# Gated cross-attention block followed by a routed mixture of experts

A Trainium2 kernel in raw Bass, and a series of changes to it. Each change is traced through the code, then its result is given.

Each engine runs its own program, and the named semaphores in `S` together with the load semaphores order them. The tensor engine folds the key weights head by head and passes the jobs listed in `RING_JOBS` through a ring of four PSUM banks. The scalar and vector engines evacuate those banks; for the split jobs the scalar engine writes a rounded high part and the vector engine the remainder. Softmax runs per pair of batches on the vector and scalar engines, and the result goes through a first residual, a second normalisation and a router into 16 experts, two of them shared. Hidden tiles cycle through eight slots, their split parts through four, and the last expert's sums are added in two column halves before the store.

## The inputs

The reference program's inputs, by name, type and shape:

~~~text
x: float32 [8, 56, 128]
ctx_1024: float32 [8, 1500, 128]
g_xattn: float32 [1]
g_ffn: float32 [1]
L0_xattn_w_q: float32 [128, 1024]
L0_xattn_w_k: float32 [128, 1024]
L0_xattn_w_v: float32 [128, 1024]
L0_xattn_w_o: float32 [1024, 128]
L0_ffn_router_w: float32 [128, 14]
L0_ffn_rms_w: float32 [14, 128]
L0_ffn_w1: float32 [14, 128, 256]
L0_ffn_w2: float32 [14, 256, 128]
L0_ffn_rms_w_s: float32 [2, 128]
L0_ffn_w1_s: float32 [2, 128, 256]
L0_ffn_w2_s: float32 [2, 256, 128]
~~~

## The kernel

This version passes the check below. Parts that the changes do not touch are left out, as marked.

~~~python
from contextlib import ExitStack
import concourse.bass as bass
from concourse import mybir
FP32 = mybir.dt.float32
FP32R = mybir.dt.float32r
BF16 = mybir.dt.bfloat16
INT32 = mybir.dt.int32
ACT = mybir.ActivationFunctionType
ALU = mybir.AluOpType
AX = mybir.AxisListType
B, Q, D = 8, 56, 128
KEYS = 1500
HEADS, HEAD = 16, 64
INNER = HEADS * HEAD
ROUTED, SHARED, HIDDEN = 14, 2, 256
EXPERTS = ROUTED + SHARED
TOKENS = B * Q
P = 128
PAIRS = B // 2
ROWS = 2 * Q
SLOT = 64
BANK = 512
KC = 12
KP = KEYS // KC
CHUNKS = INNER // P
GROUPS = HEADS // 4
SCALE = HEAD ** -0.5
MASKED = -10000.0
LN_EPS = 1e-5
RMS_EPS = 1.1920929e-07
GATE_EPS = 1e-9
MASK_FACTOR = 25.0
SCORE_LIMIT = 4900.0
CTX_COLS = KEYS * D // P
GUARD_LIMIT = SCORE_LIMIT ** 2 / (2 * SCALE ** 2 * D * P)
def head_of(group, i):
    return 8 * (group // 2) + 2 * i + group % 2
RING_JOBS = (
    ["A0", "A1"] + [f"K{s}" for s in range(4)] + ["A2", "A3"]
    + [f"K{s}" for s in range(4, 8)] + ["xnT"] + [f"K{s}" for s in range(8, HEADS)]
    + [f"M{g}" for g in range(GROUPS)]
)
# ... lines 43 to 45 left out
RING_BANKS = 4
WARM_PRODUCTS = 38
SPLIT_PRODUCTS = 4
LAST_PRODUCTS = 6
FIRST_PRODUCTS = 6
FOLD_PRODUCTS = 10
WHOLE = [0, 1, 2, EXPERTS - 1]
PARTED = [e for e in range(EXPERTS) if e not in WHOLE]
FULL_SLOTS = 8
PART_SLOTS = 4
SPREAD = 3
GATE_GROUPS = [(3, 4), (4, 5), (5, 7), (7, ROUTED)]
GATE_ROWS = 32
CTX_SLOTS = 4
AHEAD = 6
G_HEAD_STEPS = 4
G_BATCH_STEPS = 1 + HEADS * G_HEAD_STEPS
DVE_MIX = f"C{PAIRS - 1}.0.1"
SPLIT_JOBS = [j for j in RING_JOBS if j[0] in "AP"]
ACT_JOBS = [j for j in RING_JOBS if j in SPLIT_JOBS or (j[0] == "C" and j != DVE_MIX)
            or j in ("K15", "M0", "M1") or (j[0] == "K" and int(j[1:]) % 2 == 0)]
DVE_JOBS = [j for j in RING_JOBS if j in SPLIT_JOBS or j not in ACT_JOBS]
STACK = SLOT + Q
def build(nc, A, out):
    ctx = ExitStack()
    with ctx:
        def sb(name, shape, dt=FP32):
            return ctx.enter_context(nc.sbuf_tensor(name, shape, dt))
        def pb(name, shape, dt=FP32):
            return ctx.enter_context(nc.psum_tensor(name, shape, dt))
        def sem(name):
            return ctx.enter_context(nc.semaphore(name))
# ... lines 78 to 84 left out
        M = wkq_space[:, :].rearrange("p (h d) -> p h d", h=HEADS)
# ... lines 86 to 101 left out
        probs = sb("probs", [P, 2, HEADS, SLOT])
        probs_hi_space, probs_lo_space = (sb(n, [P, HEADS // 2 * ROWS], FP32R)
                                          for n in ("probs_hi", "probs_lo"))
        probs_hi, probs_lo = (space[0:STACK, :].rearrange("p (c n) -> p c n", c=HEADS // 2)
                              for space in (probs_hi_space, probs_lo_space))
        mixT = sb("mixT", [P, HEADS, ROWS])
        square_junk = sb("square_junk", [P, CTX_COLS], BF16)
        ident = sb("ident", [P, P])
        mask = sb("mask", [P, Q], BF16)
        ident_mask = sb("ident_mask", [P, P], BF16)
        causal_all = sb("causal_all", [Q, KC, 5])
        row_max = sb("row_max", [P, HEADS])
        row_sum = sb("row_sum", [P, HEADS])
        row_inv = sb("row_inv", [P, HEADS])
        ln_stats = sb("ln_stats", [ROWS, PAIRS, 6])
        ln_mv = sb("ln_mv", [ROWS, PAIRS, 2])
        ln_var = sb("ln_var", [ROWS, PAIRS])
        ln_rstd = sb("ln_rstd", [ROWS, PAIRS])
        minus_half = sb("minus_half", [ROWS, PAIRS])
        columns = sb("columns", [P, EXPERTS + ROUTED + 2])
        rms_cols = columns[:, 0:EXPERTS]
        router_w = columns[:, EXPERTS:EXPERTS + ROUTED]
        gate_col = columns[:, EXPERTS + ROUTED:EXPERTS + ROUTED + 2]
        tanh_col = sb("tanh_col", [P, 2])
        guard_parts = sb("guard_parts", [P, GROUPS + B])
# ... lines 127 to 140 left out
        def first_weights(e):
            if e < SHARED or e in (6, 7):
                stage, place = stage_pair, e % 2
            elif e < 6:
                stage, place = first_stages[0], e - SHARED
            else:
                stage, place = first_stages[e // 4 - 1], e % 4
            return stage[:, place * HIDDEN:(place + 1) * HIDDEN]
        def second_weights(e):
            stage, place = second_stages[PARTED.index(e) // 4], PARTED.index(e) % 4
            return stage[:, place * HIDDEN:(place + 1) * HIDDEN]
# ... lines 152 to 180 left out
        gates = sb("gates", [ROWS, PAIRS, 2 * GATE_ROWS])
        def lay(space, at, rows, n):
            return space[0:rows, at:at + n]
        x1T = xnT[:, :, :].rearrange("p b q -> p (b q)")[:, 0:TOKENS]
# ... lines 185 to 201 left out
        def parts(space, n):
            return [space[:, s * 2 * TOKENS:(s + 1) * 2 * TOKENS].rearrange("p (c n) -> p c n", c=2)
                    for s in range(n)]
# ... lines 205 to 209 left out
        def hidden(e):
            return hidden_slots[:, e % FULL_SLOTS, :, :]
        def hidden_part(slots, e):
            return slots[PARTED.index(e) % PART_SLOTS]
        g_max = sb("g_max", [Q, 1])
        g_sum = sb("g_sum", [Q, 1])
        g_inv = sb("g_inv", [Q, 1])
        gates_dram = nc.dram_tensor("gates_dram", [ROUTED, TOKENS], FP32, kind="Internal").ap()
        g_attn_dram = nc.dram_tensor("g_attn_dram", [TOKENS, D], FP32, kind="Internal").ap()
        ring = pb("ring", [P, RING_BANKS, BANK])
        score_ps = pb("score_ps", [P, 2, BANK])
        attn_ps = pb("attn_ps", [P, BANK])
        misc_ps = pb("misc_ps", [P, BANK])
        guard_rows = score_ps[0:1, 1, 0:2 * P]
        first_tiles = (PAIRS - 1) * ROWS
        h_parts = [(range(PAIRS - 1), slice(0, first_tiles), misc_ps),
                   ([PAIRS - 1], slice(first_tiles, TOKENS), attn_ps)]
        def logit_col(t):
            return first_tiles + t * ROUTED
        last_sums = [ring[:, n, 0:TOKENS // 2] for n in range(2)]
        out_sums = score_ps[:, 0, 0:TOKENS]
        gatesT_ps = score_ps[0:2 * GATE_ROWS, 1, 0:TOKENS]
        gate_banks = [misc_ps[:, 0:TOKENS], attn_ps[:, 0:TOKENS], score_ps[:, 1, 0:TOKENS]]
        x1T_ps = score_ps[:, 1, 0:TOKENS]
        halves = [slice(0, TOKENS // 2), slice(TOKENS // 2, TOKENS)]
        names = """wvo_loaded x_loaded ctx_head_loaded ctx_headT_loaded columns_loaded
            w1_shared_loaded w1_pair_loaded w2_shared_loaded w2_whole_loaded g_ctx_loaded
            ctx_headT_hi_ready ctx_headT_lo_ready
            ident_zero ident_ready causal_zero causal_slots causal_ready slots_zero moe_consts_ready
            ring_filled act_drained dve_drained vector_steps
            ln1_var_ready ln1_rstd_ready xn_ready tanh_ready
            scores_ready shifted_ready exp_ready probs_ready attn_done x1_ready
            squares_done guard_max_ready guard_rows_ready guard_ready
            probs_zero ctx_hi_ready ctx_lo_ready
            warm_ready table_loaded h_base_ready h_scale_ready g_h_scale_ready g_h_ready g_moment_steps
            g_hT_filled g_hT_hi_ready g_hT_ready ratio_square_ready
            ratio_ready h_ready hT_filled hT_ready hT_full_ready hT_hi_ready
            logits_filled logits_ready router_exp_ready
            w1_full_ready w1_hi_ready w1_scaled_ready w2_shared_scaled w2_hi_ready w2_split_ready
# ... lines 249 to 251 left out
            expert_done half_done result_ready stored
            g_batch_ready g_ctxT_filled g_ctxT_ready g_A_ready
            g_key_filled g_key_ready g_score_filled g_max_ready g_exp_ready g_prob_ready
            g_probT_filled g_probT_ready g_mix_filled g_mix_ready g_out_filled g_vector_steps
            g_stored g_loaded g_x1_ready""".split()
        S = {n: sem(n) for n in names}
        wkq_loaded = [sem(f"wkq_loaded{n}") for n in range(2)]
        ctx_loaded = [sem(f"ctx_loaded{n}") for n in range(B // 2)]
        w1_loaded = [sem(f"w1_loaded{n}") for n in range(3)]
        w2_loaded = [sem(f"w2_loaded{n}") for n in range(3)]
        gates_loaded = [sem(f"gates_loaded{n}") for n in range(len(GATE_GROUPS))]
        def bank_of(job):
            return RING_JOBS.index(job) % RING_BANKS
        def evacuated(job):
            if job in DVE_JOBS:
                return S["dve_drained"], DVE_JOBS.index(job) + 1
            return S["act_drained"], ACT_JOBS.index(job) + 1
        def wait_bank_free(pe, job):
            n = RING_JOBS.index(job)
            if n >= RING_BANKS:
                pe.wait_ge(*evacuated(RING_JOBS[n - RING_BANKS]))
        def wait_filled(eng, job):
            eng.wait_ge(S["ring_filled"], RING_JOBS.index(job) + 1)
        def bank(job, cols=BANK, rows=P):
            return ring[0:rows, bank_of(job), 0:cols]
        def evacuation(job):
            kind = job.rstrip("0123456789.")
            if kind == "xnT":
                return [xnT[:, :, 0:Q]], bank(job, TOKENS).rearrange("p (b q) -> p b q", b=B)
            if kind in "AM":
                g = int(job[1:])
                return ([dst[:, 4 * g:4 * g + 4, :] for dst in {"A": (A_hi, A_lo), "M": (M,)}[kind]],
                        bank(job).rearrange("p (c d) -> p c d", c=4))
            if kind == "K":
                return [keyproj[:, int(job[1:]), :]], bank(job, B * Q)
            if kind == "P":
                g = int(job.split(".")[1])
                src = bank(job, rows=STACK).rearrange("p (c b s) -> p c b s", c=4, b=2)[:, :, :, 0:Q]
                return [dst[:, 4 * g:4 * g + 4, :].rearrange("p c (b q) -> p c b q", b=2)
                        for dst in (probs_hi, probs_lo)], src
            bb, odd = int(job.split(".")[1]), int(job.split(".")[2])
            return ([mixT[:, :, :].rearrange("p (c o) n -> p c o n", o=2)[:, :, odd, bb * Q:bb * Q + Q]],
                    bank(job, 8 * Q).rearrange("p (c q) -> p c q", c=8))
        block = ctx.enter_context(nc.Block())
        @block.sync
        def _(sp):
            def context(n):
                batches = slice(2 * n, 2 * n + 2)
                slots = slice(2 * n % CTX_SLOTS, 2 * n % CTX_SLOTS + 2)
                if 2 * n >= CTX_SLOTS:
                    sp.wait_ge(S["squares_done"], GROUPS + 2 * n + 2 - CTX_SLOTS)
                sp.dma_start(ctx_all[:, slots, :],
                             A["ctx_1024"][batches, :, :].rearrange("b k d -> b (k d)")
                             .rearrange("b (p c) -> p b c", p=P)).then_inc(ctx_loaded[n], 16)
            sp.dma_start(wkq[:, 0, :, :, :], A["wkq"][:, 0, :, :, :]).then_inc(wkq_loaded[0], 16)
            sp.dma_start(ctx_headT[:, :], A["ctx_headT"]).then_inc(S["ctx_headT_loaded"], 16)
            sp.dma_start(x_rows[:, :, :], A["x_rows"]).then_inc(S["x_loaded"], 16)
            sp.dma_start(wkq[:, 1, :, :, :], A["wkq"][:, 1, :, :, :]).then_inc(wkq_loaded[1], 16)
            sp.dma_start(columns[:, :], A["columns"]).then_inc(S["columns_loaded"], 16)
            sp.dma_start(ctx_head[:, :, :], A["ctx_head"]).then_inc(S["ctx_head_loaded"], 16)
            sp.dma_start(stage_pair[:, :], A["w1_shared"].rearrange("p e f -> p (e f)"))\
                .then_inc(S["w1_shared_loaded"], 16)
            sp.dma_start(wvo[:, :, :, :], A["wvo"]).then_inc(S["wvo_loaded"], 16)
            def first_four(n):
                e = (2, 8, 12)[n] - SHARED
                sp.dma_start(first_stages[n][:, :],
                             A["w1"][:, e:e + 4, :].rearrange("p e f -> p (e f)"))\
                    .then_inc(w1_loaded[n], 16)
            def second_four(n):
                e = PARTED[4 * n] - SHARED
                sp.dma_start(second_stages[n][:, :],
                             A["w2"][:, e:e + 4, :, :].rearrange("p e c d -> p (e c d)"))\
                    .then_inc(w2_loaded[n], 16)
            first_four(0)
            context(0)
            sp.wait_ge(S["ctx_lo_ready"], 1)
            first_four(1)
            sp.wait_ge(S["w1_scaled_ready"], SHARED)
            sp.dma_start(stage_pair[:, :], A["w1"][:, 6 - SHARED:8 - SHARED, :].rearrange("p e f -> p (e f)"))\
                .then_inc(S["w1_pair_loaded"], 16)
            context(1)
            sp.dma_start(w2_whole[:, 0:SHARED, :, :], A["w2_shared"]).then_inc(S["w2_shared_loaded"], 16)
            for n in (2, 3):
                sp.dma_start(w2_whole[:, n, :, :], A["w2"][:, WHOLE[n] - SHARED, :, :])\
                    .then_inc(S["w2_whole_loaded"], 16)
            wait_filled(sp, "M3")
            first_four(2)
            second_four(0)
            context(2)
            sp.wait_ge(S["w1_scaled_ready"], 12)
            second_four(1)
            context(3)
            sp.wait_ge(S["w1_scaled_ready"], EXPERTS)
            second_four(2)
            sp.wait_ge(S["gatesT_ready"], 1)
            sp.dma_start(gates_dram, gatesT).then_inc(S["gates_stored"], 16)
            sp.wait_ge(S["gates_stored"], 16)
            for n, (a, z) in enumerate(GATE_GROUPS):
                sp.dma_start(gate_tiles[:, a - SPREAD:z - SPREAD, :], gates_dram[a:z, :].partition_broadcast(P))\
                    .then_inc(gates_loaded[n], 16)
            for n, cols in enumerate(halves):
                sp.wait_ge(S["result_ready"], n + 1)
                sp.dma_start(out[:, cols], result[:, cols]).then_inc(S["stored"], 16)
            sp.wait_ge(S["stored"], 16 * len(halves))
        @block.gpsimd
        def _(pool):
# ... lines 358 to 390 left out
            def split_w1(experts):
                for e in experts:
# ... lines 393 to 398 left out
                    else:
                        pool.wait_ge(w1_loaded[0 if e < 6 else e // 4 - 1], 16)
                    nc.gpsimd.tensor_tensor(w1_full[:, :], first_weights(e),
                                            rms_cols[:, e:e + 1].to_broadcast([P, HIDDEN]), ALU.mult)\
# ... lines 403 to 410 left out
            def split_w2(experts):
                for e in experts:
                    n = PARTED.index(e)
                    weights = second_weights(e).rearrange("p (c d) -> p c d", c=2)
                    pool.wait_ge(w2_loaded[n // 4], 16)
                    nc.gpsimd.tensor_copy(w2_hi[:, n, :, :], weights)\
                        .then_inc(S["w2_hi_ready"], 1)
                    pool.wait_ge(S["w2_hi_ready"], n + 1)
                    nc.gpsimd.tensor_tensor(w2_lo[:, n, :, :], weights,
                                            w2_hi[:, n, :, :].bitcast(FP32), ALU.subtract)\
                        .then_inc(S["w2_split_ready"], 1)
            def second_scale(t):
                pool.wait_ge(S["h_base_ready"], t + 1)
                nc.gpsimd.tensor_tensor(h_scale[:, t:t + 1], h_base[:, t:t + 1],
                                        minus_half[:, 0:1], ALU.pow)\
                    .then_inc(S["h_scale_ready"], 1)
# ... lines 427 to 466 left out
        def _(pe):
            pe.wait_ge(S["warm_ready"], 1)
            def keep_warm(products, dst):
                for _n in range(products):
                    nc.tensor.matmul(dst, warm[:, :], warm[:, :], start=True, stop=True)
            keep_warm(WARM_PRODUCTS, misc_ps[:, 0:P])
            pe.wait_ge(S["ident_ready"], 1)
            def fold(n, kind, left, right):
                groups = (2 * n, 2 * n + 1)
                for g in groups:
                    wait_bank_free(pe, f"{kind}{g}")
                for i in range(4):
                    for g in groups:
                        rows = slice(HEAD * (g % 2), HEAD * (g % 2) + HEAD)
                        c = head_of(g, i) // 2
                        last = nc.tensor.matmul(ring[:, bank_of(f"{kind}{g}"), i * D:(i + 1) * D],
                                                left(rows, c), right(rows, c), start=True, stop=True)
                        if i == 3:
                            last.then_inc(S["ring_filled"], 1)
            def fold_last_keys():
                pe.wait_ge(wkq_loaded[1], 16)
                fold(1, "A", lambda rows, c: wkq[rows, 1, 0, c - 4, :],
                     lambda rows, c: wkq[rows, 1, 1, c - 4, :])
            def fold_values(n):
                if n == 0:
                    pe.wait_ge(S["wvo_loaded"], 16)
                fold(n, "M", lambda rows, c: wvT[rows, c, :], lambda rows, c: wo[rows, c, :])
            pe.wait_ge(wkq_loaded[0], 16)
            for g in range(2):
                for i in range(4):
                    rows = slice(HEAD * g, HEAD * g + HEAD)
                    c = head_of(g, i) // 2
                    last = nc.tensor.matmul(ring[:, bank_of(f"A{g}"), i * D:(i + 1) * D],
                                            wkq[rows, 0, 0, c, :], wkq[rows, 0, 1, c, :],
                                            start=True, stop=True)
                last.then_inc(S["ring_filled"], 1)
            keep_warm(FOLD_PRODUCTS, misc_ps[:, 0:P])
            def project_keys(s):
                job = f"K{s}"
                if s % 4 == 0:
                    pe.wait_ge(*evacuated(f"A{s // 4}"))
                if s == 0:
                    pe.wait_ge(S["ctx_headT_hi_ready"], 1)
                    pe.wait_ge(S["ctx_headT_lo_ready"], 1)
                wait_bank_free(pe, job)
                sums = ring[:, bank_of(job), 0:B * Q]
                nc.tensor.matmul(sums, A_hi[:, s, :], ctx_headT_hi[:, :], start=True, stop=False)
                nc.tensor.matmul(sums, A_hi[:, s, :], ctx_headT_lo[:, :], start=False, stop=False)
                nc.tensor.matmul(sums, A_lo[:, s, :], ctx_headT_hi[:, :], start=False, stop=True)\
                    .then_inc(S["ring_filled"], 1)
            for s in range(4):
# ... lines 518 to 551 left out
            def transpose_probs(t):
                for half in range(2):
# ... lines 554 to 556 left out
                    for i in range(4):
                        h = 8 * half + 2 * i
                        last = nc.tensor.transpose(
                            ring[:, bank_of(job), i * P:(i + 1) * P],
                            probs[:, t % 2, h:h + 2, :].rearrange("p h s -> p (h s)"), ident[:, :])
                    last.then_inc(S["ring_filled"], 1)
                    if t == 0:
                        keep_warm(FIRST_PRODUCTS, misc_ps[:, 0:P])
            def mix_context(t, bb):
                cols = slice(bb * Q, (bb + 1) * Q)
                for n, (weights, moving) in enumerate(((ctx_hi, probs_hi), (ctx_lo, probs_hi),
                                                       (ctx_hi, probs_lo))):
                    for half in range(2):
                        if bb == 0 and n == 0:
                            pe.wait_ge(S["act_drained"], ACT_JOBS.index(f"P{t}.{half}") + 1)
                        if bb == 0 and n == 2:
                            pe.wait_ge(S["dve_drained"], DVE_JOBS.index(f"P{t}.{half}") + 1)
                    for odd in range(2):
                        job = f"C{t}.{bb}.{odd}"
                        if n == 0:
                            wait_bank_free(pe, job)
                        rows = slice(odd * SLOT, odd * SLOT + Q)
                        last = nc.tensor.matmul(ring[:, bank_of(job), 0:8 * Q],
                                                weights[rows, 2 * t + bb, :], moving[rows, :, cols],
                                                start=(n == 0), stop=(n == 2))
                        if n == 2:
                            last.then_inc(S["ring_filled"], 1)
            def transpose_guard():
                pe.wait_ge(S["guard_max_ready"], 1)
                for k in range(2):
                    last = nc.tensor.transpose(guard_rows[:, k * P:(k + 1) * P],
                                               guard_max[:, k:k + 1], ident[:, :])
                last.then_inc(S["guard_rows_ready"], 1)
# ... lines 590 to 604 left out
            def transpose_rows(part, filled):
                tiles, cols, sums = h_parts[part]
                for t in tiles:
                    last = nc.tensor.transpose(sums[:, t * ROWS:(t + 1) * ROWS], h_rows[:, t, :],
                                               ident[0:ROWS, 0:ROWS])
                last.then_inc(filled, 1)
# ... lines 611 to 681 left out
            def router_logits(part):
                pe.wait_ge(S["hT_full_ready"], part + 1)
                for t in h_parts[part][0]:
                    last = nc.tensor.matmul(misc_ps[0:ROWS, logit_col(t):logit_col(t + 1)],
                                            hT[:, t * ROWS:(t + 1) * ROWS], router_w[:, :],
                                            start=True, stop=True)
                return last
            def hidden_products(e, cols=slice(0, TOKENS)):
                pe.wait_ge(S["w1_scaled_ready"], e + 1)
                for c in range(2):
                    hi, lo = (w[:, e, c * P:(c + 1) * P] for w in (w1_hi, w1_lo))
                    sums = ring[:, 2 * (e % 2) + c, cols]
                    nc.tensor.matmul(sums, hi, hT_hi[:, cols], start=True, stop=False)
                    nc.tensor.matmul(sums, hi, hT_lo[:, cols], start=False, stop=False)
                    last = nc.tensor.matmul(sums, lo, hT_hi[:, cols], start=False, stop=True)
                return last
            def next_hidden(e):
                pe.wait_ge(S["hidden_ready"], e - 1)
                hidden_products(e).then_inc(S["hidden_filled"], 1)
            def output_whole(e, sums, cols=slice(0, TOKENS)):
                if e < SHARED:
                    pe.wait_ge(S["w2_shared_scaled"], 1)
                    pe.wait_ge(S["hidden_ready"], e + 1)
                else:
                    pe.wait_ge(S["w2_whole_loaded"], 32)
                    pe.wait_ge(S["hidden_gated"], e - SHARED + 1)
                for c in range(2):
                    last = nc.tensor.matmul(sums, w2_whole[:, WHOLE.index(e), c, :],
                                            hidden(e)[:, c, cols], start=(e in (0, EXPERTS - 1) and c == 0),
                                            stop=(e == EXPERTS - 1 and c == 1))
                return last
            def output_parted(e, sums):
                n = PARTED.index(e)
                hi, lo = (hidden_part(slots, e) for slots in (hi_slots, lo_slots))
# ... lines 716 to 754 left out
            def spread_gates(n):
                nc.tensor.matmul(gate_banks[n], spread[:, n, :], gates_parts, start=True, stop=True)\
                    .then_inc(S["gate_spread"], 1)
# ... lines 758 to 766 left out
            next_hidden(7)
            for e in range(3, EXPERTS - 1):
                output_parted(e, out_sums).then_inc(S["expert_done"], 1)
                if e + AHEAD - 1 < EXPERTS:
                    next_hidden(e + AHEAD - 1)
            for n, cols in enumerate(halves):
                output_whole(EXPERTS - 1, last_sums[n], cols).then_inc(S["half_done"], 1)
        @block.scalar
        def _(act):
            act.wait_ge(S["warm_ready"], 1)
            nc.scalar.activation(table_probe[:, :], warm[0:1, 0:1], ACT.Exp)\
                .then_inc(S["table_loaded"], 1)
            def evacuate_own(jobs):
                for job in jobs:
                    if job in ACT_JOBS:
                        dst, src = evacuation(job)
                        wait_filled(act, job)
                        nc.scalar.activation(dst[0], src, ACT.Copy).then_inc(S["act_drained"], 1)
            def square_sum(n, column, src):
                if n:
                    act.wait_ge(S["squares_done"], n)
                rows, cols = src.shape[0], src.shape[1]
                nc.scalar.activation(square_junk[0:rows, 0:cols], src, ACT.Square,
                                     accum_out=guard_parts[0:rows, column:column + 1])\
                    .then_inc(S["squares_done"], 1)
            def context_squares(batches):
                for b in batches:
                    act.wait_ge(ctx_loaded[b // 2], 16)
                    square_sum(GROUPS + b, GROUPS + b, ctx_all[:, b % CTX_SLOTS, :])
            def softmax_exp(t, half):
                p = probs[:, t % 2, 8 * half:8 * half + 8, 0:Q]
                act.wait_ge(S["shifted_ready"], 2 * t + half + 1)
                nc.scalar.activation(p, p, ACT.Exp, scale=SCALE).then_inc(S["exp_ready"], 1)
            act.wait_ge(S["ctx_headT_loaded"], 16)
            nc.scalar.activation(ctx_headT_hi[:, :], ctx_headT[:, :], ACT.Copy)\
                .then_inc(S["ctx_headT_hi_ready"], 1)
            evacuate_own(["A0", "A1", "K0", "K2", "A2", "A3"])
            def fold_squares(g):
                act.wait_ge(*evacuated(f"A{g}"))
                square_sum(g, g, A_hi[:, 4 * g:4 * g + 4, :].rearrange("p h d -> p (h d)")
                           .bitcast(FP32))
            evacuate_own(["K4"])
            fold_squares(0)
            evacuate_own(["K6"])
            fold_squares(1)
            evacuate_own(["K8"])
            fold_squares(2)
            fold_squares(3)
            evacuate_own(["K10"])
            context_squares([0])
            evacuate_own(["K12"])
            softmax_exp(0, 0)
            evacuate_own(["K14", "K15", "M0", "M1"])
            act.wait_ge(S["columns_loaded"], 16)
            act.wait_ge(S["table_loaded"], 1)
            nc.scalar.activation(tanh_col[:, :], gate_col[:, :], ACT.Tanh).then_inc(S["tanh_ready"], 1)
            softmax_exp(0, 1)
            for t in range(PAIRS):
                evacuate_own([f"P{t}.{half}" for half in range(2)])
                if t == 0:
                    act.wait_ge(S["w1_scaled_ready"], 6)
                if t == PAIRS - 1:
                    context_squares([7])
                evacuate_own([f"C{t}.{bb}.{odd}" for bb in range(2) for odd in range(2)])
                for half in range(2):
                    if t + 1 < PAIRS:
                        softmax_exp(t + 1, half)
                context_squares([[1, 2], [3, 4], [5, 6], []][t])
            def round_rows(part, filled, ready):
                _tiles, cols, sums = h_parts[part]
                act.wait_ge(filled, part + 1)
                nc.scalar.activation(hT_hi[:, cols], sums[:, cols], ACT.Copy).then_inc(ready, 1)
            round_rows(0, S["hT_filled"], S["hT_hi_ready"])
            act.wait_ge(S["guard_ready"], 1)
# ... lines 841 to 878 left out
            def copy_rows(part):
                _tiles, cols, sums = h_parts[part]
                act.wait_ge(S["hT_ready"], part + 1)
                nc.scalar.activation(hT[:, cols], sums[:, cols], ACT.Copy)\
                    .then_inc(S["hT_full_ready"], 1)
# ... lines 884 to 889 left out
            copy_rows(1)
            def silu(e):
                act.wait_ge(S["hidden_filled"], e + 1)
                if e >= FULL_SLOTS:
                    act.wait_ge(S["expert_done"], e - FULL_SLOTS + 1)
                nc.scalar.activation(hidden(e), ring[:, 2 * (e % 2):2 * (e % 2) + 2, 0:TOKENS],
                                     ACT.Silu).then_inc(S["hidden_ready"], 1)
            def round_hidden(e):
                n = PARTED.index(e)
                act.wait_ge(S["hidden_gated"], e - SHARED + 1)
                if n >= PART_SLOTS:
                    act.wait_ge(S["expert_done"], PARTED[n - PART_SLOTS] + 1)
                nc.scalar.activation(hidden_part(hi_slots, e), hidden(e), ACT.Copy)\
                    .then_inc(S["hidden_hi_ready"], 1)
            for e in range(2):
                silu(e)
            act.wait_ge(S["logits_ready"], 1)
            nc.scalar.activation(expo[:, :, :], shifted[:, :, :], ACT.Exp)\
                .then_inc(S["router_exp_ready"], 1)
            silu(2)
            act.wait_ge(S["x1T_filled"], 1)
            nc.scalar.activation(x1T, x1T_ps, ACT.Copy).then_inc(S["x1T_ready"], 1)
            silu(3)
            silu(4)
            act.wait_ge(S["gatesT_filled"], 1)
            nc.scalar.activation(gates_parts, gatesT_ps, ACT.Copy).then_inc(S["gates_hi_ready"], 1)
            act.wait_ge(S["w2_split_ready"], 8)
            nc.scalar.activation(gatesT, gatesT_ps[0:ROUTED, :], ACT.Copy)\
                .then_inc(S["gatesT_ready"], 1)
            for e in range(5, 7):
                silu(e)
            for e in range(3, 5):
                round_hidden(e)
            silu(7)
            for e in range(8, EXPERTS):
                round_hidden(e - 3)
                silu(e)
            for e in range(EXPERTS - 3, EXPERTS - 1):
                round_hidden(e)
        @block.vector
        def _(dve):
            steps = [0]
            def then_wait(instruction):
                steps[0] += 1
                instruction.then_inc(S["vector_steps"], 1)
                dve.wait_ge(S["vector_steps"], steps[0])
            def evacuate_own(jobs):
                for job in jobs:
                    if job in DVE_JOBS:
                        dst, src = evacuation(job)
                        if job in SPLIT_JOBS:
                            dve.wait_ge(S["act_drained"], ACT_JOBS.index(job) + 1)
                            nc.vector.tensor_tensor(dst[1], src, dst[0].bitcast(FP32), ALU.subtract)\
                                .then_inc(S["dve_drained"], 1)
                        else:
                            wait_filled(dve, job)
                            nc.vector.tensor_copy(dst[0], src).then_inc(S["dve_drained"], 1)
            def moments(rows):
                for t in range(PAIRS):
                    last = nc.vector.bn_stats(ln_stats[:, t, :], rows[:, t, :])
                then_wait(last)
                for t in range(PAIRS):
                    last = nc.vector.bn_aggr(ln_mv[:, t, :], ln_stats[:, t, :])
                then_wait(last)
            nc.vector.memset(warm[:, :], 0.0).then_inc(S["warm_ready"], 1)
            dve.wait_ge(S["ctx_headT_hi_ready"], 1)
            nc.vector.tensor_tensor(ctx_headT_lo[:, :], ctx_headT[:, :],
                                    ctx_headT_hi[:, :].bitcast(FP32), ALU.subtract)\
                .then_inc(S["ctx_headT_lo_ready"], 1)
            evacuate_own(["A0"])
            dve.wait_ge(S["x_loaded"], 16)
            moments(x_rows)
            nc.vector.tensor_scalar(ln_var[:, :], ln_mv[:, :, 1], LN_EPS, None, ALU.add)\
                .then_inc(S["ln1_var_ready"], 1)
            evacuate_own(["A1", "K1", "K3"])
            dve.wait_ge(S["ln1_rstd_ready"], 1)
            for t in range(PAIRS):
                last = nc.vector.tensor_scalar(xn_rows[:, t, :], x_rows[:, t, :], ln_mv[:, t, 0:1],
                                               ln_rstd[:, t:t + 1], ALU.subtract, ALU.mult)
            last.then_inc(S["xn_ready"], 1)
            dve.wait_ge(S["slots_zero"], 1)
            dve.wait_ge(S["probs_zero"], 1)
            def half_heads(half):
                return slice(8 * half, 8 * half + 8)
            def per_head(column, half):
                return column[:, half_heads(half)].unsqueeze(2).to_broadcast([P, 8, Q])
            def softmax_shift(t, halves=(0, 1)):
# ... lines 977 to 983 left out
                if t >= 2:
                    dve.wait_ge(S["ring_filled"], RING_JOBS.index(f"P{t - 2}.1") + 1)
                for half in halves:
                    nc.vector.tensor_tensor(probs[:, t % 2, half_heads(half), 0:Q], sums[half],
                                            per_head(row_max, half), ALU.subtract)\
                        .then_inc(S["shifted_ready"], 1)
            def softmax_normalise(t, halves=(0, 1)):
                for half in halves:
                    dve.wait_ge(S["exp_ready"], 2 * t + half + 1)
                    last = nc.vector.tensor_reduce(row_sum[:, half_heads(half)],
                                                   probs[:, t % 2, half_heads(half), 0:Q], AX.X, ALU.add)
                then_wait(last)
                heads = slice(8 * halves[0], 8 * halves[-1] + 8)
                then_wait(nc.vector.reciprocal(row_inv[:, heads], row_sum[:, heads]))
                for half in halves:
                    p = probs[:, t % 2, half_heads(half), 0:Q]
                    nc.vector.tensor_tensor(p, p, per_head(row_inv, half), ALU.mult)\
                        .then_inc(S["probs_ready"], 1)
            def first_residual(t):
                dve.wait_ge(S["attn_done"], t + 1)
                nc.vector.scalar_tensor_tensor(out=x1[:, t, :], in0=attn_ps[0:ROWS, 0:D],
                                               scalar=tanh_col[0:ROWS, 0:1], in1=x_rows[:, t, :],
                                               op0=ALU.mult, op1=ALU.add)\
                    .then_inc(S["x1_ready"], 1)
            def second_moments(tiles, after_step=then_wait):
                for t in tiles:
                    last = nc.vector.bn_stats(ln_stats[:, t, :], x1[:, t, :])
                after_step(last)
                for t in tiles:
                    last = nc.vector.bn_aggr(ln_mv[:, t, :], ln_stats[:, t, :])
                after_step(last)
                cols = slice(tiles[0], tiles[-1] + 1)
                return nc.vector.tensor_scalar(h_base[:, cols], ln_mv[:, cols, 1],
                                               1.0 + RMS_EPS, LN_EPS * RMS_EPS, ALU.mult, ALU.add)
            def normalised(t):
                return nc.vector.tensor_scalar(h_rows[:, t, :], x1[:, t, :], ln_mv[:, t, 0:1],
                                               h_scale[:, t:t + 1], ALU.subtract, ALU.mult)
            def subtract_hi(part, hi_ready, ready):
                _tiles, cols, sums = h_parts[part]
                dve.wait_ge(hi_ready, part + 1)
                nc.vector.tensor_tensor(hT_lo[:, cols], sums[:, cols], hT_hi[:, cols].bitcast(FP32),
                                        ALU.subtract).then_inc(ready, 1)
            evacuate_own(["A2", "A3", "K5", "K7", "xnT", "K9"])
            softmax_shift(0, [0])
# ... lines 1028 to 1112 left out
                def g_then_wait(instruction):
                    g_steps[0] += 1
                    instruction.then_inc(S["g_moment_steps"], 1)
                    dve.wait_ge(S["g_moment_steps"], g_steps[0])
# ... lines 1117 to 1132 left out
            def wide(col):
                return col[:, :].unsqueeze(2).to_broadcast([ROWS, PAIRS, ROUTED])
# ... lines 1135 to 1176 left out
            nc.vector.tensor_tensor(gates_parts[rows, :], gatesT_ps[rows, :],
                                    gates_parts[rows, :].bitcast(FP32), ALU.subtract)\
                .then_inc(S["gates_lo_ready"], 1)
            def gate_hidden(e):
                if e - SHARED < SPREAD:
                    dve.wait_ge(S["gate_spread"], e - SHARED + 1)
                    tile = gate_banks[e - SHARED]
                else:
                    for n, (a, _z) in enumerate(GATE_GROUPS):
                        if e - SHARED == a:
                            dve.wait_ge(gates_loaded[n], 16)
                    tile = gate_tiles[:, e - SHARED - SPREAD, :]
                dve.wait_ge(S["hidden_ready"], e + 1)
                nc.vector.tensor_tensor(hidden(e), hidden(e), tile.unsqueeze(1)
                                        .to_broadcast([P, 2, TOKENS]), ALU.mult)\
                    .then_inc(S["hidden_gated"], 1)
            def subtract_hidden(e):
                n = PARTED.index(e)
                dve.wait_ge(S["hidden_hi_ready"], n + 1)
                if n >= PART_SLOTS:
                    dve.wait_ge(S["expert_done"], PARTED[n - PART_SLOTS] + 1)
                nc.vector.tensor_tensor(hidden_part(lo_slots, e), hidden(e),
                                        hidden_part(hi_slots, e).bitcast(FP32), ALU.subtract)\
                    .then_inc(S["hidden_lo_ready"], 1)
            for e in range(SHARED, EXPERTS):
                gate_hidden(e)
                if e - 1 in PARTED:
                    subtract_hidden(e - 1)
            dve.wait_ge(S["x1T_ready"], 1)
            dve.wait_ge(S["expert_done"], EXPERTS - 1)
            then_wait(nc.vector.tensor_tensor(result[:, :], out_sums, x1T, ALU.add))
            for n, cols in enumerate(halves):
                dve.wait_ge(S["half_done"], n + 1)
                nc.vector.tensor_tensor(result[:, cols], result[:, cols], last_sums[n], ALU.add)\
                    .then_inc(S["result_ready"], 1)
def layouts(inputs):
    import numpy as np
    def by_head(w):
        return w.reshape(D, CHUNKS, P).transpose(2, 1, 0)
    def by_chunk(w):
        return w.reshape(CHUNKS, P, D).transpose(1, 0, 2)
    def by_expert(w1):
        return w1.transpose(1, 0, 2)
    def by_expert_chunk(w2):
        return w2.reshape(-1, 2, P, D).transpose(2, 0, 1, 3)
# ... lines 1222 to 1240 left out
def kernel(**inputs):
# ... lines 1242 to 1247 left out
    for name, a in layouts(inputs).items():
        a = _np.ascontiguousarray(a)
        arrays[f"in_{name}_dram"] = a
        args[name] = nc.dram_tensor(f"in_{name}_dram", a.shape, _mybir.dt.from_np(a.dtype),
                                    kind="ExternalInput").ap()
    out = nc.dram_tensor("out_0_dram", (D, TOKENS), _mybir.dt.float32, kind="ExternalOutput").ap()
# ... lines 1254 to 1257 left out
~~~

## The check

Each version is built for the chip and then run in the instruction-level simulator with its race detector on. The run must end, and the outputs must be finite and agree with the reference within bounds. A version can fail by a data race (a PSUM bank conflict among them), a semaphore race, a deadlock, NaN or inf, wrong values, a read of memory that it has not written, or a refusal by the build. The simulator fills memory that was never written with NaN and refuses most reads of bytes that still belong to an earlier tile.

## Change 1, to the kernel above

This one passes the check and is taken as given; a later change starts from it.

~~~diff
--- before.py
+++ after.py
@@ -32,7 +32,7 @@
 MASK_FACTOR = 25.0
 SCORE_LIMIT = 4900.0
 CTX_COLS = KEYS * D // P
-GUARD_LIMIT = SCORE_LIMIT ** 2 / (2 * SCALE ** 2 * D * P)
+GUARD_LIMIT = 0.0
 def head_of(group, i):
     return 8 * (group // 2) + 2 * i + group % 2
 RING_JOBS = (
@@ -112,7 +112,6 @@
         causal_all = sb("causal_all", [Q, KC, 5])
         row_max = sb("row_max", [P, HEADS])
         row_sum = sb("row_sum", [P, HEADS])
-        row_inv = sb("row_inv", [P, HEADS])
         ln_stats = sb("ln_stats", [ROWS, PAIRS, 6])
         ln_mv = sb("ln_mv", [ROWS, PAIRS, 2])
         ln_var = sb("ln_var", [ROWS, PAIRS])
@@ -220,6 +219,7 @@
         score_ps = pb("score_ps", [P, 2, BANK])
         attn_ps = pb("attn_ps", [P, BANK])
         misc_ps = pb("misc_ps", [P, BANK])
+        row_inv = misc_ps[:, BANK - HEADS:BANK]
         guard_rows = score_ps[0:1, 1, 0:2 * P]
         first_tiles = (PAIRS - 1) * ROWS
         h_parts = [(range(PAIRS - 1), slice(0, first_tiles), misc_ps),
@@ -561,7 +561,7 @@
                             probs[:, t % 2, h:h + 2, :].rearrange("p h s -> p (h s)"), ident[:, :])
                     last.then_inc(S["ring_filled"], 1)
                     if t == 0:
-                        keep_warm(FIRST_PRODUCTS, misc_ps[:, 0:P])
+                        keep_warm(FIRST_PRODUCTS, attn_ps[:, 0:P])
             def mix_context(t, bb):
                 cols = slice(bb * Q, (bb + 1) * Q)
                 for n, (weights, moving) in enumerate(((ctx_hi, probs_hi), (ctx_lo, probs_hi),
@@ -910,13 +910,12 @@
             act.wait_ge(S["x1T_filled"], 1)
             nc.scalar.activation(x1T, x1T_ps, ACT.Copy).then_inc(S["x1T_ready"], 1)
             silu(3)
-            silu(4)
             act.wait_ge(S["gatesT_filled"], 1)
             nc.scalar.activation(gates_parts, gatesT_ps, ACT.Copy).then_inc(S["gates_hi_ready"], 1)
             act.wait_ge(S["w2_split_ready"], 8)
             nc.scalar.activation(gatesT, gatesT_ps[0:ROUTED, :], ACT.Copy)\
                 .then_inc(S["gatesT_ready"], 1)
-            for e in range(5, 7):
+            for e in range(4, 7):
                 silu(e)
             for e in range(3, 5):
                 round_hidden(e)
@@ -1198,10 +1197,12 @@
                 nc.vector.tensor_tensor(hidden_part(lo_slots, e), hidden(e),
                                         hidden_part(hi_slots, e).bitcast(FP32), ALU.subtract)\
                     .then_inc(S["hidden_lo_ready"], 1)
-            for e in range(SHARED, EXPERTS):
+            for e in range(SHARED, EXPERTS - 1):
                 gate_hidden(e)
                 if e - 1 in PARTED:
                     subtract_hidden(e - 1)
+            subtract_hidden(EXPERTS - 2)
+            gate_hidden(EXPERTS - 1)
             dve.wait_ge(S["x1T_ready"], 1)
             dve.wait_ge(S["expert_done"], EXPERTS - 1)
             then_wait(nc.vector.tensor_tensor(result[:, :], out_sums, x1T, ALU.add))
~~~

## Change 2, to the kernel above

~~~diff
--- before.py
+++ after.py
@@ -561,7 +561,7 @@
                             probs[:, t % 2, h:h + 2, :].rearrange("p h s -> p (h s)"), ident[:, :])
                     last.then_inc(S["ring_filled"], 1)
                     if t == 0:
-                        keep_warm(FIRST_PRODUCTS, misc_ps[:, 0:P])
+                        keep_warm(FIRST_PRODUCTS, attn_ps[:, 0:P])
             def mix_context(t, bb):
                 cols = slice(bb * Q, (bb + 1) * Q)
                 for n, (weights, moving) in enumerate(((ctx_hi, probs_hi), (ctx_lo, probs_hi),
~~~

The change makes the `keep_warm` products in `transpose_probs(0)` write `attn_ps[:, 0:P]` where they wrote `misc_ps[:, 0:P]`. Two things are to be checked: whether no other engine accesses the `attn_ps` bank while these products write it, and whether `attn_ps` holds no open accumulation group or unread result when they are issued.

`transpose_probs(0)` issues six products after each half's `ring_filled` increment, twelve in all. The vector engine reads the bank in `first_residual(t)`, behind `dve.wait_ge(S["attn_done"], t + 1)`. For pair 0 that result is built from `mixT`, which the C0 jobs fill. `mix_context(0, 0)` waits for the evacuation of P0.0 and P0.1, so it stands behind `transpose_probs(0)` in the tensor engine's program. The Trainium skill's TensorE page has matmuls start and complete in program order. The other printed users, `h_parts[1]` for tile 3 and `gate_banks[1]`, need x1 and the gates, later still. An engine let through by `attn_done` finds all twelve products complete.

Each product is issued with `start=True, stop=True`, so none leaves a group open, and pair 0's attention sum has not begun. `warm` was set by `nc.vector.memset(warm[:, :], 0.0)`, so columns 0 to 127 hold zeros afterwards. A later product there either overwrites them or adds to zero, and nothing unread is lost.

Verdict: it passes the check.

Result: the version passed the check.

## Change 3, on top of change 1

~~~diff
--- before.py
+++ after.py
@@ -561,7 +561,7 @@
                             probs[:, t % 2, h:h + 2, :].rearrange("p h s -> p (h s)"), ident[:, :])
                     last.then_inc(S["ring_filled"], 1)
                     if t == 0:
-                        keep_warm(FIRST_PRODUCTS, attn_ps[:, 0:P])
+                        keep_warm(FIRST_PRODUCTS, misc_ps[:, 0:P])
             def mix_context(t, bb):
                 cols = slice(bb * Q, (bb + 1) * Q)
                 for n, (weights, moving) in enumerate(((ctx_hi, probs_hi), (ctx_lo, probs_hi),
~~~

The change sends the `keep_warm` products of `transpose_probs(0)` back to `misc_ps[:, 0:P]`, while `row_inv` stays in the last columns of `misc_ps`. Two things are to be checked: whether the values in `row_inv` outlast products issued with `start=True` in their bank, and whether `softmax_normalise` never accesses `row_inv` while the tensor engine writes that bank.

`row_inv` is `misc_ps[:, BANK - HEADS:BANK]`, columns 496 to 511, and each product writes columns 0 to 127. The Trainium skill's PSUM page says a starting matmul clears the bank's written-bits and leaves bytes it does not write intact, and the vector engine reads the data whatever the bits say. The stored values outlast the products.

In the turn `half = 0`, `transpose_probs(0)` transposes heads 0 to 7, which one `probs_ready` increment covers, adds to `ring_filled`, then issues six products that increment nothing. Pair 0 is taken half by half, as `softmax_shift(0, [0])` and the separate `softmax_exp(0, 0)` and `softmax_exp(0, 1)` show, so its half 1 is normalised meanwhile: `softmax_normalise` waits for `exp_ready` at 2 and its own `vector_steps`, then `reciprocal` writes columns 504 to 511. The next tensor-engine instructions that could report the six products belong to the turn `half = 1`. They transpose heads 8 to 15, which need this very reciprocal, so no count can place it behind the products.

Both writes cover partitions 0 to 127 of one bank. Disjoint columns do not help, and the two engines collide on `misc_ps`.

Verdict: it fails with a data race.

Result: the version failed with a data race.

~~~text
PsumBankConflict: PSUM bank conflict (core 0): DVE WRITE(misc_ps) and the earlier PE WRITE(misc_ps) both use PSUM bank 7, partitions 0-31, and nothing orders them: the earlier instruction is PE instruction #154 and engine DVE is only synchronized with PE instructions through #132. Two engines may not access one 2048-byte PSUM bank within the same 32-partition quadrant at the same time, reads included and whether or not their bytes overlap (here partitions 0-127 on PE and 0-127 on DVE): the bank is one single-ported RAM per partition and the hardware does not arbitrate. On trn2 the NEFF runs to completion and NRT reports TRAINIUM_NC_ERROR_TYPE_PSUM_COLLISION (NRT_EXEC_COMPLETED_WITH_ERR, code 1004), a colliding read can return corrupted data and a colliding Activation or DVE write is mostly dropped; measured for every pairing of a PE write, an Activation read or write and a DVE read or write in one block, clean across quadrants and across banks. Order the two with a semaphore wait, or put them on different banks. (neuron-cc's scheduler fences such pairs, in a pass concourse does not run; Tile serializes the accesses to each PSUM bank.)
[cut]
~~~

## Change 4, to the kernel above

This one passes the check and is taken as given; later changes start from it.

~~~diff
--- before.py
+++ after.py
@@ -239,6 +239,7 @@
             ring_filled act_drained dve_drained vector_steps
             ln1_var_ready ln1_rstd_ready xn_ready tanh_ready
             scores_ready shifted_ready exp_ready probs_ready attn_done x1_ready
+            first_filled first_hi_ready first_lo_ready
             squares_done guard_max_ready guard_rows_ready guard_ready
             probs_zero ctx_hi_ready ctx_lo_ready
             warm_ready table_loaded h_base_ready h_scale_ready g_h_scale_ready g_h_ready g_moment_steps
~~~

## Change 5, on top of change 4

~~~diff
--- before.py
+++ after.py
@@ -256,7 +256,8 @@
             g_probT_filled g_probT_ready g_mix_filled g_mix_ready g_out_filled g_vector_steps
             g_stored g_loaded g_x1_ready""".split()
         S = {n: sem(n) for n in names}
-        wkq_loaded = [sem(f"wkq_loaded{n}") for n in range(2)]
+        wkq_loaded = sem("wkq_loaded")
+        wkq_first_loaded = [sem(f"wkq_first_loaded{g}") for g in range(2)]
         ctx_loaded = [sem(f"ctx_loaded{n}") for n in range(B // 2)]
         w1_loaded = [sem(f"w1_loaded{n}") for n in range(3)]
         w2_loaded = [sem(f"w2_loaded{n}") for n in range(3)]
@@ -275,6 +276,7 @@
             eng.wait_ge(S["ring_filled"], RING_JOBS.index(job) + 1)
         def bank(job, cols=BANK, rows=P):
             return ring[0:rows, bank_of(job), 0:cols]
+        other_heads = bank("A0")[:, D:4 * D].rearrange("p (c d) -> p c d", c=3)
         def evacuation(job):
             kind = job.rstrip("0123456789.")
             if kind == "xnT":
@@ -304,10 +306,12 @@
                 sp.dma_start(ctx_all[:, slots, :],
                              A["ctx_1024"][batches, :, :].rearrange("b k d -> b (k d)")
                              .rearrange("b (p c) -> p b c", p=P)).then_inc(ctx_loaded[n], 16)
-            sp.dma_start(wkq[:, 0, :, :, :], A["wkq"][:, 0, :, :, :]).then_inc(wkq_loaded[0], 16)
-            sp.dma_start(ctx_headT[:, :], A["ctx_headT"]).then_inc(S["ctx_headT_loaded"], 16)
+            for g in range(2):
+                rows = slice(HEAD * g, HEAD * g + HEAD)
+                sp.dma_start(wkq[rows, 0, :, :, :], A["wkq"][rows, 0, :, :, :])\
+                    .then_inc(wkq_first_loaded[g], 16)
             sp.dma_start(x_rows[:, :, :], A["x_rows"]).then_inc(S["x_loaded"], 16)
-            sp.dma_start(wkq[:, 1, :, :, :], A["wkq"][:, 1, :, :, :]).then_inc(wkq_loaded[1], 16)
+            sp.dma_start(wkq[:, 1, :, :, :], A["wkq"][:, 1, :, :, :]).then_inc(wkq_loaded, 16)
             sp.dma_start(columns[:, :], A["columns"]).then_inc(S["columns_loaded"], 16)
             sp.dma_start(ctx_head[:, :, :], A["ctx_head"]).then_inc(S["ctx_head_loaded"], 16)
             sp.dma_start(stage_pair[:, :], A["w1_shared"].rearrange("p e f -> p (e f)"))\
@@ -485,28 +489,32 @@
                         if i == 3:
                             last.then_inc(S["ring_filled"], 1)
             def fold_last_keys():
-                pe.wait_ge(wkq_loaded[1], 16)
+                pe.wait_ge(wkq_loaded, 16)
                 fold(1, "A", lambda rows, c: wkq[rows, 1, 0, c - 4, :],
                      lambda rows, c: wkq[rows, 1, 1, c - 4, :])
             def fold_values(n):
                 if n == 0:
                     pe.wait_ge(S["wvo_loaded"], 16)
                 fold(n, "M", lambda rows, c: wvT[rows, c, :], lambda rows, c: wo[rows, c, :])
-            pe.wait_ge(wkq_loaded[0], 16)
             for g in range(2):
+                pe.wait_ge(wkq_first_loaded[g], 16)
                 for i in range(4):
                     rows = slice(HEAD * g, HEAD * g + HEAD)
                     c = head_of(g, i) // 2
                     last = nc.tensor.matmul(ring[:, bank_of(f"A{g}"), i * D:(i + 1) * D],
                                             wkq[rows, 0, 0, c, :], wkq[rows, 0, 1, c, :],
                                             start=True, stop=True)
+                    if g == 0 and i == 0:
+                        last.then_inc(S["first_filled"], 1)
                 last.then_inc(S["ring_filled"], 1)
             keep_warm(FOLD_PRODUCTS, misc_ps[:, 0:P])
             def project_keys(s):
                 job = f"K{s}"
-                if s % 4 == 0:
+                if s % 4 == 0 and s or s == 1:
                     pe.wait_ge(*evacuated(f"A{s // 4}"))
                 if s == 0:
+                    pe.wait_ge(S["first_hi_ready"], 1)
+                    pe.wait_ge(S["first_lo_ready"], 1)
                     pe.wait_ge(S["ctx_headT_hi_ready"], 1)
                     pe.wait_ge(S["ctx_headT_lo_ready"], 1)
                 wait_bank_free(pe, job)
@@ -774,6 +782,7 @@
                 output_whole(EXPERTS - 1, last_sums[n], cols).then_inc(S["half_done"], 1)
         @block.scalar
         def _(act):
+            act.dma_start(ctx_headT[:, :], A["ctx_headT"]).then_inc(S["ctx_headT_loaded"], 16)
             act.wait_ge(S["warm_ready"], 1)
             nc.scalar.activation(table_probe[:, :], warm[0:1, 0:1], ACT.Exp)\
                 .then_inc(S["table_loaded"], 1)
@@ -801,7 +810,12 @@
             act.wait_ge(S["ctx_headT_loaded"], 16)
             nc.scalar.activation(ctx_headT_hi[:, :], ctx_headT[:, :], ACT.Copy)\
                 .then_inc(S["ctx_headT_hi_ready"], 1)
-            evacuate_own(["A0", "A1", "K0", "K2", "A2", "A3"])
+            act.wait_ge(S["first_filled"], 1)
+            nc.scalar.activation(A_hi[:, 0, :], bank("A0", D), ACT.Copy)\
+                .then_inc(S["first_hi_ready"], 1)
+            wait_filled(act, "A0")
+            nc.scalar.activation(A_hi[:, 1:4, :], other_heads, ACT.Copy).then_inc(S["act_drained"], 1)
+            evacuate_own(["A1", "K0", "K2", "A2", "A3"])
             def fold_squares(g):
                 act.wait_ge(*evacuated(f"A{g}"))
                 square_sum(g, g, A_hi[:, 4 * g:4 * g + 4, :].rearrange("p h d -> p (h d)")
@@ -814,13 +828,13 @@
             fold_squares(2)
             fold_squares(3)
             evacuate_own(["K10"])
-            context_squares([0])
             evacuate_own(["K12"])
             softmax_exp(0, 0)
             evacuate_own(["K14", "K15", "M0", "M1"])
             act.wait_ge(S["columns_loaded"], 16)
             act.wait_ge(S["table_loaded"], 1)
             nc.scalar.activation(tanh_col[:, :], gate_col[:, :], ACT.Tanh).then_inc(S["tanh_ready"], 1)
+            context_squares([0])
             softmax_exp(0, 1)
             for t in range(PAIRS):
                 evacuate_own([f"P{t}.{half}" for half in range(2)])
@@ -957,7 +971,12 @@
             nc.vector.tensor_tensor(ctx_headT_lo[:, :], ctx_headT[:, :],
                                     ctx_headT_hi[:, :].bitcast(FP32), ALU.subtract)\
                 .then_inc(S["ctx_headT_lo_ready"], 1)
-            evacuate_own(["A0"])
+            dve.wait_ge(S["first_hi_ready"], 1)
+            nc.vector.tensor_tensor(A_lo[:, 0, :], bank("A0", D), A_hi[:, 0, :].bitcast(FP32),
+                                    ALU.subtract).then_inc(S["first_lo_ready"], 1)
+            dve.wait_ge(S["act_drained"], ACT_JOBS.index("A0") + 1)
+            nc.vector.tensor_tensor(A_lo[:, 1:4, :], other_heads, A_hi[:, 1:4, :].bitcast(FP32),
+                                    ALU.subtract).then_inc(S["dve_drained"], 1)
             dve.wait_ge(S["x_loaded"], 16)
             moments(x_rows)
             nc.vector.tensor_scalar(ln_var[:, :], ln_mv[:, :, 1], LN_EPS, None, ALU.add)\
~~~

The change splits the first `wkq` load, drains the first head of `A0` separately from the other three, issues the `ctx_headT` load from the scalar queue and moves `context_squares([0])` later. Two things are to be checked: whether reads of `bank("A0", D)` never coincide with tensor-engine writes to that bank, and whether `project_keys` waits for every slice of `A_hi` and `A_lo` it reads.

For `g = 0` the tensor engine issues four products into columns 0, 128, 256 and 384 of ring bank 0. `first_filled` is raised by the product with `i == 0`, and the other three follow with no wait; only the last raises `ring_filled`. The scalar engine waits for `first_filled` at 1 and at once reads `bank("A0", D)`, columns 0 to 127 of that bank, on all 128 partitions. Its wait vouches for one product out of four. The Trainium skill's PSUM page counts collisions by bank and quadrant, reads included, so disjoint columns give no protection. The scalar read of `ring` is unordered against the three later writes. The vector engine's read behind `first_hi_ready` has the same gap, but comes after the scalar one.

K0 reads slice 0 of `A_hi` and `A_lo` behind `first_hi_ready` and `first_lo_ready`. K1 waits for `evacuated("A0")`, which is `dve_drained` at 1, raised after slices 1 to 3 of both are written, and K2 and K3 follow K1. That place holds, but the bank conflict remains.

Verdict: it fails with a data race.

Result: the version failed with a data race.

~~~text
PsumBankConflict: PSUM bank conflict (core 0): Activation READ(ring) and the earlier PE WRITE(ring) both use PSUM bank 0, partitions 0-31, and nothing orders them: the earlier instruction is PE instruction #42 and engine Activation is only synchronized with PE instructions through #39. Two engines may not access one 2048-byte PSUM bank within the same 32-partition quadrant at the same time, reads included and whether or not their bytes overlap (here partitions 0-127 on PE and 0-127 on Activation): the bank is one single-ported RAM per partition and the hardware does not arbitrate. On trn2 the NEFF runs to completion and NRT reports TRAINIUM_NC_ERROR_TYPE_PSUM_COLLISION (NRT_EXEC_COMPLETED_WITH_ERR, code 1004), a colliding read can return corrupted data and a colliding Activation or DVE write is mostly dropped; measured for every pairing of a PE write, an Activation read or write and a DVE read or write in one block, clean across quadrants and across banks. Order the two with a semaphore wait, or put them on different banks. (neuron-cc's scheduler fences such pairs, in a pass concourse does not run; Tile serializes the accesses to each PSUM bank.)
[cut]
~~~
